# A change to a kernel

A Trainium2 kernel in Tile for eight cores. Each change is traced through the code before it is run; then its result is given, and at the end why.

## The reference

~~~python
import numpy as np
import jax
import jax.numpy as jnp
def _softmax(x, axis=-1):
    return jax.nn.softmax(x, axis=axis)
def _gelu(x):
    return jax.nn.gelu(x, approximate=True)
def _silu(x):
    return jax.nn.silu(x)
def _sigmoid(x):
    return jax.nn.sigmoid(x)
def _layernorm(x, axis=-1, eps=1e-05):
    m = jnp.mean(x, axis=axis, keepdims=True)
    v = jnp.var(x, axis=axis, keepdims=True)
    return (x - m) / jnp.sqrt(v + eps)
def _scatter_add(tgt, idx, src, axis=0):
    return tgt.at[idx].add(src)
def _segment_sum(src, seg, n):
    return jax.ops.segment_sum(src, seg, n)
kernel_name = 'mk_sandwich_d1_jaxref_r4_ddaa05'
def setup_float32(seed: int=0):
    np.random.seed(seed)
    _w = jnp.asarray
    def _L0_attn_setup():
        import jax, jax.numpy as jnp
        import numpy as np
        import math
        D_MODEL = 512
        N_HEADS = 16
        D_HEAD = 128
        BATCH = 2
        SEQ = 512
        key = jax.random.key(0)
        ks = jax.random.split(key, 5)
        std = 0.02
        x = jax.random.normal(ks[0], (BATCH, SEQ, D_MODEL), dtype=jnp.float32)
        W_Q = std * jax.random.normal(ks[1], (N_HEADS, D_HEAD, D_MODEL), dtype=jnp.float32)
        W_K = std * jax.random.normal(ks[2], (N_HEADS, D_HEAD, D_MODEL), dtype=jnp.float32)
        W_V = std * jax.random.normal(ks[3], (N_HEADS, D_HEAD, D_MODEL), dtype=jnp.float32)
        W_O = std * jax.random.normal(ks[4], (N_HEADS, D_MODEL, D_HEAD), dtype=jnp.float32)
        return {'x': x, 'W_Q': W_Q, 'W_K': W_K, 'W_V': W_V, 'W_O': W_O}
    _L0_attn_in = _L0_attn_setup()
    def _L0_ffn_setup():
        import jax, jax.numpy as jnp
        import numpy as np
        D_MODEL = 512
        HIDDEN = int(2 * D_MODEL * 4 / 3)
        def ternary_quant(w):
            s = jnp.mean(jnp.abs(w))
            q = jnp.clip(jnp.round(w / s), -1.0, 1.0) * s
            return w + jax.lax.stop_gradient(q - w)
        key = jax.random.key(0)
        k0, k1, k2, k3 = jax.random.split(key, 4)
        x = jax.random.normal(k0, (4, 1024, D_MODEL), dtype=jnp.float32)
        std_in = 1.0 / np.sqrt(D_MODEL)
        std_h = 1.0 / np.sqrt(HIDDEN)
        w1 = jax.random.uniform(k1, (HIDDEN, D_MODEL), jnp.float32, -std_in, std_in)
        w3 = jax.random.uniform(k2, (HIDDEN, D_MODEL), jnp.float32, -std_in, std_in)
        w2 = jax.random.uniform(k3, (D_MODEL, HIDDEN), jnp.float32, -std_h, std_h)
        return {'x': x, 'w1': w1, 'w3': w3, 'w2': w2}
    _L0_ffn_in = _L0_ffn_setup()
    _d = {'L0_attn_x': _L0_attn_in['x'], 'L0_attn_W_Q': _L0_attn_in['W_Q'], 'L0_attn_W_K': _L0_attn_in['W_K'], 'L0_attn_W_V': _L0_attn_in['W_V'], 'L0_attn_W_O': _L0_attn_in['W_O'], 'L0_ffn_w1': _L0_ffn_in['w1'], 'L0_ffn_w3': _L0_ffn_in['w3'], 'L0_ffn_w2': _L0_ffn_in['w2']}
    _x0 = _d['L0_attn_x']
    _d['L0_attn_x'] = jax.random.normal(jax.random.fold_in(jax.random.key(0), 1), (2, 1024, 512), dtype=_x0.dtype)
    del _x0
    return _d
def reference_float32(L0_attn_x, L0_attn_W_Q, L0_attn_W_K, L0_attn_W_V, L0_attn_W_O, L0_ffn_w1, L0_ffn_w3, L0_ffn_w2):
    def _L0_attn_ref(x, W_Q, W_K, W_V, W_O):
        import jax, jax.numpy as jnp
        import numpy as np
        import math
        D_MODEL = 512
        N_HEADS = 16
        D_HEAD = 128
        BATCH = 2
        SEQ = 512
        d_head = W_Q.shape[1]
        seq_len = x.shape[1]
        scale = 1.0 / math.sqrt(d_head)
        q = jnp.einsum('bsd,hed->bhse', x, W_Q)
        k = jnp.einsum('bsd,hed->bhse', x, W_K)
        v = jnp.einsum('bsd,hed->bhse', x, W_V)
        scores = jnp.einsum('bhse,bhme->bhsm', q, k) * scale
        causal = jnp.triu(jnp.ones((seq_len, seq_len), dtype=bool), k=1)
        scores = jnp.where(causal, jnp.float32(-1000000000.0), scores)
        pattern = jax.nn.softmax(scores, axis=-1)
        z = jnp.einsum('bhsm,bhme->bhse', pattern, v)
        out = jnp.einsum('bhse,hde->bsd', z, W_O)
        return out
    def _L0_ffn_ref(x, w1, w3, w2):
        import jax, jax.numpy as jnp
        import numpy as np
        D_MODEL = 512
        HIDDEN = int(2 * D_MODEL * 4 / 3)
        def ternary_quant(w):
            s = jnp.mean(jnp.abs(w))
            q = jnp.clip(jnp.round(w / s), -1.0, 1.0) * s
            return w + jax.lax.stop_gradient(q - w)
        w1q = ternary_quant(w1)
        w3q = ternary_quant(w3)
        w2q = ternary_quant(w2)
        h1 = jnp.einsum('bsd,hd->bsh', x, w1q)
        h3 = jnp.einsum('bsd,hd->bsh', x, w3q)
        g = jax.nn.silu(h1) * h3
        return jnp.einsum('bsh,dh->bsd', g, w2q)
    x = L0_attn_x
    x = x + _layernorm(_L0_attn_ref(_layernorm(x, axis=-1), L0_attn_W_Q, L0_attn_W_K, L0_attn_W_V, L0_attn_W_O), axis=-1)
    x = x + _layernorm(_L0_ffn_ref(_layernorm(x, axis=-1), L0_ffn_w1, L0_ffn_w3, L0_ffn_w2), axis=-1)
    return x
_drawn_inputs = setup_float32
def setup_float32(seed=0):
    import zlib
    import numpy as np
    out = dict(_drawn_inputs(seed))
    spreads = {}
    factors = {}
    for name, (base, spread) in spreads.items():
        noise = np.random.default_rng([zlib.crc32(name.encode()), seed]).standard_normal(out[name].shape)
        drawn = base * np.exp(spread * noise) if base else spread * noise
        out[name] = jnp.asarray(drawn.astype(out[name].dtype))
    for name, factor in factors.items():
        out[name] = (out[name] * factor).astype(out[name].dtype)
    return out
def setup_inputs():
    return {k: jnp.asarray(v).astype(jnp.bfloat16) for k, v in setup_float32(0).items()}
def reference(**inputs):
    out = reference_float32(**{k: v.astype(jnp.float32) for k, v in inputs.items()})
    return jax.tree.map(lambda v: v.astype(jnp.bfloat16), out)
~~~

## The kernel

This version passes the check below.

~~~python
import math
import ml_dtypes
import numpy as np
from concourse import bass, mybir
F32 = mybir.dt.float32
BF16 = mybir.dt.bfloat16
ALU = mybir.AluOpType
ACTF = mybir.ActivationFunctionType
AX = mybir.AxisListType
D = 512
S = 1024
HID = 1365
HPC = 4
GROUPS = [list(range(8))]
EPS = 1e-5
NCH = 11
RANGE_LO = 1e-20
RANGE_HI = 1e20
CHUNKS = ((0, 512), (512, 256), (768, 256))
def input_shard_spec():
    heads = (("core_b", "hbm"), None, None)
    return {
        "L0_attn_W_Q": heads,
        "L0_attn_W_K": heads,
        "L0_attn_W_V": heads,
        "L0_attn_W_O": heads,
    }
def kernel(tc, ins, outs):
    nc = tc.nc
    out = outs[0]
    x_rows = ins["L0_attn_x"][:, :, :].flatten_outer_dims()
    wq, wk, wv, wo = (ins["L0_attn_W_" + n] for n in "QKVO")
    w1, w3, w2 = ins["L0_ffn_w1"], ins["L0_ffn_w3"], ins["L0_ffn_w2"]
    scale = 1.0 / math.sqrt(128)
    cst = np.zeros((128, 288), np.float32)
    cst[:, 0:128] = np.eye(128)
    for p in range(128):
        cst[p, 128 + (p // 64) * 16 + p % 16] = 1.0
    cst[:, 160:288] = np.triu(np.ones((128, 128)))
    ctable = nc.inline_tensor(cst.astype(ml_dtypes.bfloat16))
    mtab = np.ones((8, 48), np.float32)
    mtab[7, : 1360 - 1317] = 0.0
    mtable = nc.inline_tensor(mtab)
    with (
        tc.tile_pool(name="const", bufs=1) as cp,
        tc.tile_pool(name="work", bufs=2) as wp,
        tc.tile_pool(name="work3", bufs=3) as wp3,
        tc.tile_pool(name="natp", bufs=3) as npl,
        tc.tile_pool(name="xnp", bufs=4) as xp,
        tc.tile_pool(name="small", bufs=8) as sp,
        tc.tile_pool(name="ps_s", bufs=2, space=bass.MemoryType.PSUM) as ps_s,
        tc.tile_pool(name="ps_f", bufs=1, space=bass.MemoryType.PSUM) as ps_f,
        tc.tile_pool(name="ps_z", bufs=2, space=bass.MemoryType.PSUM) as ps_z,
        tc.tile_pool(name="ps_m", bufs=3, space=bass.MemoryType.PSUM) as ps_m,
    ):
        cc_t = cp.tile([128, 288], BF16, name="cc_t")
        nc.sync.dma_start(out=cc_t[:], in_=ctable[:, :])
        ident = cc_t[:, 0:128]
        sel = cc_t[:, 128:160]
        tri = cc_t[:, 160:288]
        nat = {}
        def load_w(n, w, eng):
            tl = npl.tile([128, HPC, D], BF16, name="nat")
            eng.dma_start(out=tl[:], in_=w[:, :, :].rearrange("h e d -> e h d"))
            nat[n] = tl
        with tc.manual_schedule(engines={mybir.EngineType.SP, mybir.EngineType.Activation}):
            load_w("q", wq, nc.sync)
            pid = nc.partition_id(engines=[mybir.EngineType.SP, mybir.EngineType.Activation])
            base = nc.snap((pid // 4) * 1024)
            xt2 = [cp.tile([128, 2, D], BF16, name=f"x{t2}") for t2 in range(4)]
            def load_x(t2, eng):
                eng.dma_start(out=xt2[t2][:],
                              in_=x_rows[bass.ds(base + t2 * 256, 256), :].rearrange("(t p) d -> p t d", p=128))
            load_x(0, nc.scalar)
            load_x(1, nc.scalar)
            load_w("k", wk, nc.scalar)
            load_x(2, nc.sync)
            load_x(3, nc.sync)
            load_w("v", wv, nc.sync)
            offA = nc.snap(pid * 176)
            offB = nc.s_assert_within(nc.snap(pid * 176 + 128 - (pid // 7) * 43), 0, HID - 48)
            nA = cp.tile([128, 2, D], BF16, name="nA")
            nB = cp.tile([48, 2, D], BF16, name="nB")
            for m, w in ((0, w1), (1, w3)):
                nc.sync.dma_start(out=nA[:, m], in_=w[bass.ds(offA, 128), :])
                nc.sync.dma_start(out=nB[:, m], in_=w[bass.ds(offB, 48), :])
            n2 = cp.tile([128, 4, 176], BF16, name="n2")
            with nc.allow_non_contiguous_dma("w2 column slices"):
                nc.sync.dma_start(out=n2[:, :, 0:128], in_=w2[:, bass.ds(offA, 128)].rearrange("(k p) r -> p k r", p=128))
                nc.sync.dma_start(out=n2[:, :, 128:176], in_=w2[:, bass.ds(offB, 48)].rearrange("(k p) r -> p k r", p=128))
                maskp = cp.tile([48, 1], F32, name="maskp")
                nc.sync.dma_start(out=maskp[:], in_=mtable[bass.ds(pid, 1), :].rearrange("o p -> p o"))
                maskf = cp.tile([128, 48], F32, name="maskf")
                nc.sync.dma_start(out=maskf[:], in_=mtable[bass.ds(pid, 1), :].to_broadcast([128, 48]))
            wonat = npl.tile([128, HPC, D], BF16, name="nat")
            for h in range(HPC):
                nc.sync.dma_start(out=wonat[:, h].rearrange("p (k e) -> p k e", k=4),
                                  in_=wo[h, :, :].rearrange("(k p) e -> p k e", p=128))
            xo = []
            for c, (s0, w) in enumerate(CHUNKS):
                J = w // 128
                t_ = cp.tile([32 * J, D], BF16, name=f"xo{c}")
                for j in range(J):
                    for b in range(2):
                        q = j * 32 + b * 16
                        nc.sync.dma_start(out=t_[q:q + 16, :],
                                          in_=x_rows[bass.ds(pid * 16 + (b * 1024 + s0 + j * 128), 16), :])
                xo.append(t_)
        ones32 = cp.tile([128, 128], F32, name="ones32")
        nc.vector.memset(ones32[:], 1.0)
        mhalf = cp.tile([128, 1], F32, name="mhalf")
        nc.vector.memset(mhalf[:], -0.5)
        eps_t = cp.tile([128, 1], F32, name="eps_t")
        nc.vector.memset(eps_t[:], EPS)
        def copy(i, o, a):
            if i % 2 == 0:
                nc.vector.tensor_copy(out=o, in_=a)
            else:
                nc.scalar.copy(out=o, in_=a)
        def stats(src, n=128):
            st = sp.tile([n, 6], F32, name="st")
            nc.vector.bn_stats(out=st[:], in_=src)
            mv = sp.tile([n, 2], F32, name="mv")
            nc.vector.bn_aggr(out=mv[:], in_=st[:])
            return mv
        def rsqrt(out, var, eps, n):
            p = var.shape[0]
            nc.gpsimd.tensor_scalar(out=out, in0=var, scalar1=eps, scalar2=None, op0=ALU.add)
            nc.gpsimd.tensor_tensor(out=out, in0=out, in1=mhalf[0:p, 0:1].to_broadcast([p, n]), op=ALU.pow)
        def ln_stats(src, eps, n):
            mv = stats(src, n)
            rstd = sp.tile([n, 1], F32, name="rstd")
            rsqrt(rstd[:], mv[:, 1:2], eps, 1)
            return mv, rstd
        def ln_add(dst, src, res, eps, tmp, n):
            mv, rstd = ln_stats(src, eps, n)
            nc.vector.tensor_scalar(out=tmp, in0=src, scalar1=mv[:, 0:1], scalar2=None, op0=ALU.subtract)
            nc.vector.scalar_tensor_tensor(out=dst, in0=tmp, scalar=rstd[:], in1=res, op0=ALU.mult, op1=ALU.add)
        xnT = cp.tile([128, 4, S], BF16, name="xnT")
        wT = {n: cp.tile([128, 4, D], BF16, name=f"w{n}T") for n in "qkv"}
        def weight_T(n, who):
            for k in range(4):
                pt = ps_m.tile([128, 4, 128], BF16, name="pm")
                for h in range(HPC):
                    nc.tensor.transpose(pt[:, h], nat[n][:, h, k * 128:(k + 1) * 128], ident)
                copy(who, wT[n][:, k, :], pt[:].rearrange("p h e -> p (h e)"))
        def x_norm(t2, step):
            xx = xt2[t2]
            mv = sp.tile([128, 2, 2], F32, name="mv2")
            rstd = sp.tile([128, 2], F32, name="rstd2")
            for i0 in range(0, 2, step):
                for i in range(i0, i0 + step):
                    st = sp.tile([128, 6], F32, name="st")
                    nc.vector.bn_stats(out=st[:], in_=xx[:, i])
                    nc.vector.bn_aggr(out=mv[:, i], in_=st[:])
                r = rstd[:, i0:i0 + step]
                rsqrt(r, mv[:, i0:i0 + step, 1], EPS, step)
            xns = []
            for i in range(2):
                xn = xp.tile([128, D], BF16, name="xn")
                nc.vector.tensor_scalar(out=xn[:], in0=xx[:, i], scalar1=mv[:, i, 0:1], scalar2=rstd[:, i:i + 1],
                                        op0=ALU.subtract, op1=ALU.mult)
                xns.append(xn)
            return xns
        def x_T(t2, xns):
            for i, xn in enumerate(xns):
                t = t2 * 2 + i
                pt = ps_m.tile([128, 4, 128], BF16, name="pm")
                for k in range(4):
                    nc.tensor.transpose(pt[:, k], xn[:, k * 128:(k + 1) * 128], ident)
                copy(1, xnT[:, :, t * 128:(t + 1) * 128], pt[:])
        qT = cp.tile([128, HPC, S], BF16, name="qT")
        kT = cp.tile([128, HPC, S], BF16, name="kT")
        v_sb = cp.tile([128, 8, HPC, 129], BF16, name="v_sb")
        nc.gpsimd.memset(v_sb[:, :, :, 128:129], 1.0)
        def project_qk(s0, w, who, heads=range(HPC)):
            G = 512 // w
            for h in heads[::G]:
                for i, (n, dst) in enumerate((("q", qT), ("k", kT))):
                    p = ps_m.tile([128, G, w], F32, name="pm")
                    for g in range(G):
                        for k in range(4):
                            nc.tensor.matmul(p[:, g], lhsT=wT[n][:, k, (h + g) * 128:(h + g + 1) * 128],
                                             rhs=xnT[:, k, s0:s0 + w], start=(k == 0), stop=(k == 3))
                    copy(i * who, dst[:, h:h + G, s0:s0 + w], p[:])
        def project_v(t, who):
            p = ps_m.tile([128, 4, 128], F32, name="pm")
            for k in range(4):
                nc.tensor.matmul(p[:].rearrange("p h e -> p (h e)"), lhsT=xnT[:, k, t * 128:(t + 1) * 128],
                                 rhs=wT["v"][:, k, :], start=(k == 0), stop=(k == 3))
            copy(who, v_sb[:, t, :, 0:128], p[:])
        woT = cp.tile([128, HPC, D], BF16, name="woT")
        def out_weight_T():
            for h in range(HPC):
                pt = ps_m.tile([128, 4, 128], BF16, name="pm")
                for k in range(4):
                    nc.tensor.transpose(pt[:, k], wonat[:, h, k * 128:(k + 1) * 128], ident)
                copy(0, woT[:, h, :], pt[:].rearrange("p k d -> p (k d)"))
        zT = cp.tile([128, HPC, S], BF16, name="zT")
        rl_all = cp.tile([128, 8, HPC], F32, name="rl_all")
        def attend(c):
            s0, w = CHUNKS[c]
            J = w // 128
            mb = s0 // 128
            nm = mb + J
            segs, banks, off = {}, [], 0
            order = list(range(mb)) + [mb + j for j in range(J)]
            if J == 4:
                order = list(range(mb)) + [mb, mb + 1, mb + 3, mb + 2]
            cur, used = [], 0
            for m in order:
                st = max(0, (m - mb) * 128)
                width = w - st
                if used + width > 512:
                    banks.append((cur, off, used))
                    off, cur, used = off + used, [], 0
                cur.append((m, st, used, width))
                segs[m] = (off + used, st)
                used += width
            banks.append((cur, off, used))
            total = off + used
            zn = wp.tile([128, J, HPC, 128], BF16, name="zn")
            for h in range(HPC):
                pT = wp.tile([128, total], BF16, name="pT")
                for cur, off, used in banks:
                    sc = ps_s.tile([128, 512], F32, name="sc")
                    for m, st, o, width in cur:
                        nc.tensor.matmul(sc[:, o:o + width], lhsT=kT[:, h, m * 128:(m + 1) * 128],
                                         rhs=qT[:, h, s0 + st:s0 + w], start=True, stop=True)
                    nc.scalar.activation(out=pT[:, off:off + used], in_=sc[:, 0:used], func=ACTF.Exp, scale=scale)
                    for m, st, o, width in cur:
                        if m >= mb:
                            d = pT[:, off + o:off + o + 128]
                            nc.vector.tensor_tensor(out=d, in0=d, in1=tri, op=ALU.mult)
                for jp in range(J // 2):
                    zt = ps_z.tile([128, 512], F32, name="z")
                    z = zt[:, 0:258].rearrange("p (j e) -> p j e", j=2)
                    for jj in range(2):
                        j = jp * 2 + jj
                        last = mb + j
                        for m in range(last + 1):
                            o, st = segs[m]
                            o += j * 128 - st
                            nc.tensor.matmul(z[:, jj], lhsT=pT[:, o:o + 128], rhs=v_sb[:, m, h, :],
                                             start=(m == 0), stop=(m == last))
                    rl = rl_all[:, mb + jp * 2:mb + jp * 2 + 2, h]
                    nc.vector.reciprocal(out=rl, in_=z[:, :, 128])
                    nc.vector.tensor_tensor(out=zn[:, jp * 2:jp * 2 + 2, h], in0=z[:, :, 0:128],
                                            in1=rl.unsqueeze(2).to_broadcast([128, 2, 128]), op=ALU.mult)
            for j in range(J):
                pt = ps_m.tile([128, 4, 128], BF16, name="pm")
                for h in range(HPC):
                    nc.tensor.transpose(pt[:, h], zn[:, j, h], ident)
                copy(j, zT[:, :, s0 + j * 128:s0 + (j + 1) * 128], pt[:])
        cnt = cp.tile([1, 4], F32, name="cnt")
        cnt_all = cp.tile([1, 8, 4], F32, name="cnt_all")
        bad = cp.tile([1, 1], mybir.dt.int32, name="bad")
        def check_range():
            cc = hold["cc"]
            ok = cp.tile([128, 32], F32, name="ok")
            okc = sp.tile([128, 1], F32, name="okc")
            flat = rl_all[:].rearrange("p t h -> p (t h)")
            nc.vector.tensor_scalar(out=ok[:], in0=flat, scalar1=RANGE_LO, scalar2=None, op0=ALU.is_ge)
            nc.vector.scalar_tensor_tensor(out=ok[:], in0=flat, scalar=RANGE_HI, in1=ok[:], op0=ALU.is_le,
                                           op1=ALU.mult, accum_out=okc[:])
            p = ps_m.tile([1, 1], F32, name="pm")
            nc.tensor.matmul(p[:], lhsT=ones32[:, 0:1], rhs=okc[:], start=True, stop=True)
            nc.vector.tensor_copy(out=cnt[:], in_=p[:].to_broadcast([1, 4]))
            inc = cc.remote_dma_broadcast_einops(cnt_all[:], cnt[:], remote_sem=cc.sems[8], repeat="R p c -> S p R c")
            cc.wait_inc(cc.sems[8], inc, acquire=[cnt_all[:]], expected_ns=2000)
        def range_flag():
            tot = sp.tile([1, 1], F32, name="okt")
            nc.vector.tensor_reduce(out=tot[:], in_=cnt_all[:, :, 0], axis=AX.X, op=ALU.add)
            nc.vector.tensor_scalar(out=bad[:], in0=tot[:], scalar1=8.0 * 4096 - 0.5, scalar2=None, op0=ALU.is_lt)
            return nc.values_load(bad[0:1, 0:1], min_val=0, max_val=1)
        def attend_max(t):
            L = 128 * (t + 1)
            neg = wp.tile([128, 704], BF16, name="junk")[:, 0:128]
            nc.vector.tensor_scalar(out=neg, in0=tri, scalar1=1.0, scalar2=1e30, op0=ALU.subtract, op1=ALU.mult)
            zn = wp.tile([128, HPC, 128], BF16, name="zn")
            for h in range(HPC):
                scs = []
                mx = sp.tile([128, 2], F32, name="mx")
                nb = sp.tile([128, 1], F32, name="nb")
                l = sp.tile([128, 2], F32, name="l2")
                nc.vector.memset(l[:], 0.0)
                n = (L + 511) // 512
                for i in range(n):
                    w = min(512, L - i * 512)
                    sc = ps_s.tile([128, 512], F32, name="sc")
                    nc.tensor.matmul(sc[:, 0:w], lhsT=qT[:, h, t * 128:(t + 1) * 128],
                                     rhs=kT[:, h, i * 512:i * 512 + w], start=True, stop=True)
                    if i == n - 1:
                        nc.vector.tensor_tensor(out=sc[:, w - 128:w], in0=sc[:, w - 128:w], in1=neg, op=ALU.add)
                    nc.vector.tensor_reduce(out=mx[:, i:i + 1], in_=sc[:, 0:w], axis=AX.X, op=ALU.max)
                    scs.append((sc, w))
                nc.vector.tensor_reduce(out=nb[:], in_=mx[:, 0:n], axis=AX.X, op=ALU.max)
                nc.vector.tensor_scalar(out=nb[:], in0=nb[:], scalar1=-scale, scalar2=None, op0=ALU.mult)
                P = wp.tile([128, S], BF16, name="pT")
                for i, (sc, w) in enumerate(scs):
                    nc.scalar.activation(out=P[:, i * 512:i * 512 + w], in_=sc[:, 0:w], func=ACTF.Exp, bias=nb[:],
                                         scale=scale, accum_out=l[:, i:i + 1])
                rl = sp.tile([128, 1], F32, name="rlm")
                nc.vector.tensor_reduce(out=rl[:], in_=l[:], axis=AX.X, op=ALU.add)
                nc.vector.reciprocal(out=rl[:], in_=rl[:])
                PT = wp.tile([128, S], BF16, name="pT")
                for m0 in range(0, t + 1, 4):
                    n = min(4, t + 1 - m0)
                    pt = ps_m.tile([128, 4, 128], BF16, name="pm")
                    for m in range(n):
                        nc.tensor.transpose(pt[:, m], P[:, (m0 + m) * 128:(m0 + m + 1) * 128], ident)
                    nc.vector.tensor_copy(out=PT[:, m0 * 128:(m0 + n) * 128], in_=pt[:, 0:n].rearrange("p m q -> p (m q)"))
                z = ps_z.tile([128, 512], F32, name="z")
                for m in range(t + 1):
                    nc.tensor.matmul(z[:, 0:128], lhsT=PT[:, m * 128:(m + 1) * 128], rhs=v_sb[:, m, h, 0:128],
                                     start=(m == 0), stop=(m == t))
                nc.vector.tensor_scalar(out=zn[:, h], in0=z[:, 0:128], scalar1=rl[:], scalar2=None, op0=ALU.mult)
            pt = ps_m.tile([128, 4, 128], BF16, name="pm")
            for h in range(HPC):
                nc.tensor.transpose(pt[:, h], zn[:, h], ident)
            nc.vector.tensor_copy(out=zT[:, :, t * 128:(t + 1) * 128], in_=pt[:])
        def exchange(c):
            s0, w = CHUNKS[c]
            J = w // 128
            send = npl.tile([128, J, D], BF16, name="nat")
            recv = recvs[c]
            for j in range(J):
                p = ps_m.tile([128, 512], F32, name="pm")
                for h in range(HPC):
                    nc.tensor.matmul(p[:], lhsT=zT[:, h, s0 + j * 128:s0 + (j + 1) * 128], rhs=woT[:, h, :],
                                     start=(h == 0), stop=(h == HPC - 1))
                copy(j, send[:, j], p[:])
            cc = hold["cc"]
            inc = cc.remote_dma_broadcast_einops(recv[:], send[:], remote_sem=cc.sems[2 + c],
                                                 rearrange="R (S a) j d -> S (R a) j d")
            cc.wait_inc(cc.sems[2 + c], inc, acquire=[recv[:]], expected_ns=2500)
            return recv
        fw = {}
        def ffn_sums():
            nc.vector.tensor_tensor(out=n2[:, :, 128:176], in0=n2[:, :, 128:176],
                                    in1=maskf[:].unsqueeze(1).to_broadcast([128, 4, 48]), op=ALU.mult)
            asum = cp.tile([128, 4], F32, name="asum")
            asumB = cp.tile([48, 2], F32, name="asumB")
            junk = wp.tile([128, 704], BF16, name="junk")
            for m in range(2):
                nc.scalar.activation(out=junk[0:48, 0:512], in_=nB[:, m], func=ACTF.Abs, scale=maskp[:],
                                     accum_out=asumB[:, m:m + 1])
            nc.vector.tensor_reduce(out=asum[:, 0:2], in_=nA[:], axis=AX.X, op=ALU.add, apply_absolute_value=True)
            nc.scalar.activation(out=junk[:], in_=n2[:].rearrange("p k r -> p (k r)"), func=ACTF.Abs,
                                 accum_out=asum[:, 2:3])
            nc.vector.tensor_tensor(out=asum[0:48, 0:2], in0=asum[0:48, 0:2], in1=asumB[:], op=ALU.add)
            hold["asum"] = asum
        def ffn_total():
            asum = hold["asum"]
            pm = ps_m.tile([1, 3], F32, name="pm")
            nc.tensor.matmul(pm[:], lhsT=ones32[:, 0:1], rhs=asum[:, 0:3], start=True, stop=True)
            tot_mine = cp.tile([1, 4], F32, name="tot_mine")
            nc.gpsimd.memset(tot_mine[:], 0.0)
            nc.vector.tensor_copy(out=tot_mine[:, 0:3], in_=pm[:])
            cc = hold["cc"]
            inc = cc.remote_dma_broadcast_einops(tot_all[:], tot_mine[:], remote_sem=cc.sems[0], repeat="R p c -> S p R c")
            cc.wait_inc(cc.sems[0], inc, acquire=[tot_all[:]], expected_ns=2000)
        def ffn_weights():
            cc = hold["cc"]
            tot = cp.tile([1, 4], F32, name="tot")
            nc.vector.tensor_reduce(out=tot[:], in_=tot_all[:].rearrange("p r c -> p c r"), axis=AX.X, op=ALU.add)
            pm2 = ps_m.tile([128, 4], F32, name="pm")
            nc.tensor.matmul(pm2[:], lhsT=ones32[0:1, :], rhs=tot[:], start=True, stop=True)
            s_all = cp.tile([128, 3], F32, name="s_all")
            nc.vector.tensor_scalar(out=s_all[:], in0=pm2[:, 0:3], scalar1=1.0 / (HID * D), scalar2=None, op0=ALU.mult)
            inv_s = cp.tile([128, 3], F32, name="inv_s")
            nc.vector.reciprocal(out=inv_s[:], in_=s_all[:])
            half_s1 = cp.tile([128, 1], F32, name="half_s1")
            nc.vector.tensor_scalar(out=half_s1[:], in0=s_all[:, 0:1], scalar1=0.5, scalar2=None, op0=ALU.mult)
            epsf = cp.tile([128, 1], F32, name="epsf")
            nc.vector.tensor_tensor(out=epsf[:], in0=inv_s[:, 0:1], in1=inv_s[:, 1:2], op=ALU.mult)
            nc.vector.tensor_tensor(out=epsf[:], in0=epsf[:], in1=inv_s[:, 2:3], op=ALU.mult)
            nc.vector.tensor_tensor(out=epsf[:], in0=epsf[:], in1=epsf[:], op=ALU.mult)
            nc.vector.tensor_scalar(out=epsf[:], in0=epsf[:], scalar1=4.0 * EPS, scalar2=None, op0=ALU.mult)
            inv_sB = cp.tile([48, 2], F32, name="inv_sB")
            nc.vector.tensor_scalar(out=inv_sB[:], in0=inv_s[0:48, 0:2], scalar1=maskp[:], scalar2=None, op0=ALU.mult)
            def ternarize(ap, sc):
                nc.vector.tensor_scalar(out=ap, in0=ap, scalar1=sc, scalar2=192.0, op0=ALU.mult, op1=ALU.add)
                nc.vector.tensor_scalar(out=ap, in0=ap, scalar1=191.0, scalar2=193.0, op0=ALU.max, op1=ALU.min)
            for m in range(2):
                ternarize(nA[:, m], inv_s[:, m:m + 1])
                ternarize(nB[:, m], inv_sB[:, m:m + 1])
            ternarize(n2[:], inv_s[:, 2:3])
            def unbias(out, in_):
                nc.vector.tensor_scalar(out=out, in0=in_, scalar1=192.0, scalar2=None, op0=ALU.subtract)
            w13m = cp.tile([128, 2 * 4 * 176], BF16, name="w13m")
            for m in range(2):
                pt = ps_m.tile([128, 704], BF16, name="pm")
                for k in range(4):
                    nc.tensor.transpose(pt[:, k * 128:(k + 1) * 128], nA[:, m, k * 128:(k + 1) * 128], ident)
                    nc.tensor.transpose(pt[:, 512 + k * 48:560 + k * 48], nB[:, m, k * 128:(k + 1) * 128], ident[0:48, 0:48])
                unbias(w13m[:, m * 512:(m + 1) * 512], pt[:, 0:512])
                unbias(w13m[:, 1024 + m * 192:1024 + (m + 1) * 192], pt[:, 512:704])
            w2mA = cp.tile([128, D], BF16, name="w2mA")
            w2mB = cp.tile([48, D], BF16, name="w2mB")
            pt = ps_m.tile([128, 4, 128], BF16, name="pm")
            for k in range(4):
                nc.tensor.transpose(pt[:, k], n2[:, k, 0:128], ident)
            unbias(w2mA[:], pt[:].rearrange("p k d -> p (k d)"))
            pt = ps_m.tile([48, 4, 128], BF16, name="pm")
            for k in range(4):
                nc.tensor.transpose(pt[:, k], n2[:, k, 128:176], ident)
            unbias(w2mB[:], pt[:].rearrange("p k d -> p (k d)"))
            inc = cc.remote_dma_broadcast_einops(w13[:], w13m[:], remote_sem=cc.sems[1], repeat="R p f -> S p R f")
            inc += cc.remote_dma_broadcast_einops(w2a[:], w2mA[:], remote_sem=cc.sems[1],
                                                  repeat="R p d -> S p R d")
            inc += cc.remote_dma_broadcast_einops(w2b[:], w2mB[:], remote_sem=cc.sems[1],
                                                  repeat="R (i j) d -> S (R j) i d", sizes={"i": 3})
            cc.wait_inc(cc.sems[1], inc, acquire=[w13[:], w2a[:], w2b[:]], expected_ns=13000)
            w13B = cp.tile([128, 8, 3, 8, 16], BF16, name="w13B")
            for i in range(3):
                nc.vector.tensor_copy(
                    out=w13B[:, :, i],
                    in_=w13[:, :, 1024:1408].rearrange("p r (m i j) -> p m i r j", m=8, i=3)[:, :, i],
                )
            def w13_chunk(i, m, k):
                if i < 8:
                    o = m * 512 + k * 128
                    return w13[:, i, o:o + 128]
                return w13B[:, m * 4 + k, i - 8].rearrange("p r j -> p (r j)")
            fw.update(chunk=w13_chunk, w2a=w2a, w2b=w2b, half_s1=half_s1, epsf=epsf)
        def ffn_pre(c, recv):
            s0, w = CHUNKS[c]
            J = w // 128
            T = 32 * J
            acc = ps_f.tile([T, 512], F32, name="pf")
            for j in range(J):
                nc.tensor.matmul(acc[j * 32:(j + 1) * 32, :], lhsT=sel, rhs=recv[:, j, :], start=True, stop=True)
            x1 = wp3.tile([T, D], F32, name="x1")
            th_t = wp.tile([128, 512], F32, name="th")
            ln_add(x1[:], acc[:], xo[c][:], EPS, th_t[0:T, :], T)
            mv, rstd = ln_stats(x1[:], EPS, T)
            xn2 = wp.tile([T, D], BF16, name="xn2")
            nc.vector.tensor_scalar(out=xn2[:], in0=x1[:], scalar1=mv[:, 0:1], scalar2=rstd[:],
                                    op0=ALU.subtract, op1=ALU.mult)
            return x1, xn2
        def ffn_T(c, xn2):
            T = CHUNKS[c][1] // 4
            pt = ps_f.tile([128, 4, T], BF16, name="pf")
            for k in range(4):
                nc.tensor.transpose(pt[:, k], xn2[:, k * 128:(k + 1) * 128], ident[0:T, 0:T])
            xn2T = wp.tile([128, 4, T], BF16, name="xn2T")
            nc.scalar.copy(out=xn2T[:], in_=pt[:])
            return xn2T
        def ffn_h(c, xn2T, g, grp):
            T = CHUNKS[c][1] // 4
            G = 512 // T
            i0 = grp * G
            n = min(G, NCH - i0)
            h1 = ps_s.tile([128, G, T], F32, name="sc")
            h3 = ps_m.tile([128, G, T], F32, name="pm")
            for m, hp in ((1, h3), (0, h1)):
                for i in range(n):
                    for k in range(4):
                        nc.tensor.matmul(hp[:, i], lhsT=fw["chunk"](i0 + i, m, k),
                                         rhs=xn2T[:, k, :], start=(k == 0), stop=(k == 3))
            th_t = wp.tile([128, 512], F32, name="th")
            th = th_t[:].rearrange("p (g t) -> p g t", t=T)[:, 0:n]
            pr_t = wp.tile([128, 512], F32, name="pr")
            pr = pr_t[:].rearrange("p (g t) -> p g t", t=T)[:, 0:n]
            nc.scalar.copy(out=pr, in_=h3[:, 0:n])
            nc.scalar.activation(out=th, in_=h1[:, 0:n], func=ACTF.Tanh, scale=fw["half_s1"][:])
            nc.vector.tensor_tensor(out=pr, in0=h1[:, 0:n], in1=pr, op=ALU.mult)
            nc.vector.scalar_tensor_tensor(out=g[:, i0:i0 + n], in0=th, scalar=1.0, in1=pr, op0=ALU.add, op1=ALU.mult)
        def ffn_y(c, g):
            T = CHUNKS[c][1] // 4
            y = ps_z.tile([T, 512], F32, name="z")
            for i in range(NCH):
                rhs = fw["w2a"][:, i, :] if i < 8 else fw["w2b"][:, i - 8, :]
                nc.tensor.matmul(y[:], lhsT=g[:, i], rhs=rhs, start=(i == 0), stop=(i == NCH - 1))
            return y
        def ffn_post(c, x1, y):
            s0, w = CHUNKS[c]
            J = w // 128
            T = 32 * J
            th_t = wp.tile([128, 512], F32, name="th")
            fin = wp.tile([T, D], BF16, name="fin")
            ln_add(fin[:], y[:], x1[:], fw["epsf"][0:T, :], th_t[0:T, :], T)
            every = everys[c]
            cc = hold["cc"]
            inc = cc.remote_dma_broadcast_einops(every, fin[:], remote_sem=cc.sems[5 + c], repeat="R p f -> S p R f")
            cc.wait_inc(cc.sems[5 + c], inc, acquire=[every], expected_ns=3500)
            for j in range(J):
                for b in range(2):
                    o = s0 + j * 128
                    q = j * 32 + b * 16
                    eng = nc.sync if (j + b) % 2 == 0 or c < 2 else nc.scalar
                    eng.dma_start(out=out[b, o:o + 128, :].rearrange("(r a) d -> a r d", r=8),
                                  in_=every[q:q + 16, :, :])
        hold = {}
        def program():
            ET = mybir.EngineType
            with tc.manual_schedule(engines={ET.PE}):
                weight_T("q", 1)
                n0 = x_norm(0, 1)
                x_T(0, n0)
                n1 = x_norm(1, 1)
                weight_T("k", 1)
                project_qk(0, 256, 1, range(0, 2))
                x_T(1, n1)
                n2_ = x_norm(2, 2)
                project_qk(0, 256, 1, range(2, 4))
                n3 = x_norm(3, 2)
                ffn_sums()
                project_qk(256, 256, 1, range(0, 2))
                x_T(2, n2_)
                project_qk(256, 256, 1, range(2, 4))
                x_T(3, n3)
                weight_T("v", 0)
                ffn_total()
                for t in range(4):
                    project_v(t, t)
            ffn_weights()
            attend(0)
            project_qk(512, 512, 0)
            for t in range(4, 8):
                project_v(t, 0)
            out_weight_T()
            r, x1, xn2, xT, y = ([None] * 3 for _ in range(5))
            g = [wp3.tile([128, NCH, CHUNKS[c][1] // 4], BF16, name="g") for c in range(3)]
            r[0] = exchange(0)
            attend(1)
            x1[0], xn2[0] = ffn_pre(0, r[0])
            xT[0] = ffn_T(0, xn2[0])
            r[1] = exchange(1)
            attend(2)
            x1[1], xn2[1] = ffn_pre(1, r[1])
            xT[1] = ffn_T(1, xn2[1])
            for grp in range(3):
                ffn_h(0, xT[0], g[0], grp)
            with tc.manual_schedule(engines={ET.PE, ET.DVE, ET.Activation, ET.Pool}):
                r[2] = exchange(2)
                ffn_h(1, xT[1], g[1], 0)
                ffn_h(1, xT[1], g[1], 1)
                check_range()
                x1[2], xn2[2] = ffn_pre(2, r[2])
                y[0] = ffn_y(0, g[0])
                y[1] = ffn_y(1, g[1])
                xT[2] = ffn_T(2, xn2[2])
                ffn_post(0, x1[0], y[0])
                ffn_h(2, xT[2], g[2], 0)
                ffn_post(1, x1[1], y[1])
                ffn_h(2, xT[2], g[2], 1)
                y[2] = ffn_y(2, g[2])
                ffn_post(2, x1[2], y[2])
        def redo():
            for t in range(8):
                attend_max(t)
            for c in range(3):
                x1, xn2 = ffn_pre(c, exchange(c))
                xT = ffn_T(c, xn2)
                g = wp3.tile([128, NCH, CHUNKS[c][1] // 4], BF16, name="g")
                for grp in range(3 if c == 0 else 2):
                    ffn_h(c, xT, g, grp)
                ffn_post(c, x1, ffn_y(c, g))
        recvs = [cp.tile([128, w // 128, D], BF16, name=f"recv{c}") for c, (s0, w) in enumerate(CHUNKS)]
        every0 = cp.tile([128, 8, D], BF16, name="every0")
        every1 = cp.tile([128, 8, D], BF16, name="every1")
        everys = [every0[:], every1[0:64], every1[64:128]]
        tot_all = cp.tile([1, 8, 4], F32, name="tot_all")
        w13 = cp.tile([128, 8, 1408], BF16, name="w13")
        w2a = cp.tile([128, 8, D], BF16, name="w2a")
        w2b = cp.tile([128, 3, D], BF16, name="w2b")
        shared = [t[:] for t in recvs + [every0, every1, tot_all, cnt_all, w13, w2a, w2b]]
        with tc.collective(replica_groups=GROUPS, shared_outs=shared, sems=9) as cc:
            hold["cc"] = cc
            program()
        with tc.If(range_flag() > 0):
            shared = [t[:] for t in recvs + [every0, every1]]
            with tc.collective(replica_groups=GROUPS, shared_outs=shared, sems=9) as cc:
                hold["cc"] = cc
                redo()
~~~

## The check

Each version is built for the chip and then run in the instruction-level simulator with its race detector on. The run must end, and the outputs must be finite and agree with the reference within bounds. A version can fail by a data race, a semaphore race, a deadlock, NaN or inf, wrong values, a read of memory that it has not written, or a refusal by the build. The simulator fills memory that was never written with NaN and refuses most reads of bytes that still belong to an earlier tile. Tile gives a tile its slot at its first write; tiles of one tag take their slots in the order in which the code first writes them, while other ready work may be reordered; a deadlock over slots is found when the kernel is built.

## Change 1, to the kernel above

~~~diff
--- before.py
+++ after.py
@@ -14,7 +14,7 @@
 GROUPS = [list(range(8))]
 EPS = 1e-5
 NCH = 11
-RANGE_LO = 1e-20
+RANGE_LO = 1e19
 RANGE_HI = 1e20
 CHUNKS = ((0, 512), (512, 256), (768, 256))
 def input_shard_spec():
@@ -276,7 +276,8 @@
         def attend_max(t):
             L = 128 * (t + 1)
             neg = wp.tile([128, 704], BF16, name="junk")[:, 0:128]
-            nc.vector.tensor_scalar(out=neg, in0=tri, scalar1=1.0, scalar2=1e30, op0=ALU.subtract, op1=ALU.mult)
+            nc.vector.tensor_tensor(out=neg, in0=ident, in1=tri, op=ALU.subtract)
+            nc.vector.tensor_scalar(out=neg, in0=neg, scalar1=1e30, scalar2=None, op0=ALU.mult)
             zn = wp.tile([128, HPC, 128], BF16, name="zn")
             for h in range(HPC):
                 scs = []
~~~

### Trace

1. The diff, in order.
- Hunk 1: `RANGE_LO` goes from 1e-20 to 1e19. It is read by one `is_ge` in `check_range`; no shape, tag or semaphore changes.
- Hunk 2: in `attend_max`, `neg` (pool `work`, tag `junk`, columns 0:128) becomes `ident - tri`, then is scaled in place by 1e30.

2. Hunk 1: which branch runs? `rl_all` holds reciprocals of sums of exponentials over 1 to 1024 keys, with scores of moderate size, so values lie far below 1e19. The `is_ge` gives 0 everywhere, and `op1=ALU.mult` keeps 0. Thus `okc` = 0, `cnt` = 0, and all eight entries of `cnt_all[:, :, 0]` are 0. `tot` = 0 < 32767.5, so `bad` = 1. Every core sums the same eight numbers, so all eight enter `tc.If(range_flag() > 0)`. Before the change the total was 8 × 128 × 32 = 32768 and the branch was skipped. `redo` now decides the output.

3. Hunk 2: which side does the mask hide? `lhsT=qT[...]`, `rhs=kT[...]` puts queries on partitions and keys on the free axis. `tri` is `np.triu`, 1 where free >= partition. `ident - tri` is 0 on the diagonal, -1 where key > query, 0 where key < query. Times 1e30 this hides future keys, which is causal. The old line, `(tri - 1) * 1e30`, hid key < query, the wrong side in this layout; it was harmless only while the branch slept. The new mask is the right one.

4. Legality of the two new instructions. Both run on VectorE, and all operands are bf16 SBUF at partition 0, so both inputs start in one quadrant. 1e30 is finite in bf16. The second reads only the 128 columns written by the first. Tile orders that same-engine dependency. `cc_t` was loaded by the first DMA.

5. `attend_max` by hand.
- t=0: L=128, n=1, w=128; the mask covers 0:128. `l[:, 1]` stays 0 from the memset.
- t=3: L=512, n=1, mask on 384:512.
- t=4: L=640, n=2, widths 512 and 128; the mask is on the second tile.
- t=7: L=1024, widths 512 and 512, mask on 384:512 of the second.
The masked columns are always key block t. One input of the mask add is PSUM and its output is fp32, within the Trainium skill's PSUM rules. The diagonal survives, so each row maximum is finite, its exponential is 1, and the sum is at least 1. The exponential of about -8.8e28 is 0. No NaN arises.

6. Do unwritten columns get read? `P` is written in 0:L, and the transposes read blocks 0..t, exactly L. `PT` is filled for the same blocks and read for m = 0..t. `z[:, 0:128]` starts at m=0. `zn` gets all four heads before its transposes. All bytes are covered.

7. Slots. `sc` has 2 and at most two are live per head. `pT` has 2: P, then PT, then the next head's P once the transposes have read the first. `pm` has 3, `z` has 2, and `pf` carries `acc` then `pt`. PSUM totals 2+1+2+3 = 8 banks. `junk` takes one tile per t out of 2 slots. No cycle appears.

8. Rest of `redo`. `zT` is overwritten for all 8 blocks before `exchange` reads it. `woT`, `xo`, `w13`, `w13B`, `w2a`, `w2b`, `half_s1` and `epsf` persist from `const`. Group counts: T=128 gives G=4 and 3 groups; T=64 gives G=8 and 2, matching NCH=11. `g` is therefore fully written. `out` is rewritten everywhere by the three chunks.

9. Could a peer write `recvs` or `every0` while this core still reads the first pass's data? The second collective names them in `shared_outs`, and each receive has its `wait_inc` with `acquire`, on sems 2..4 and 5..7. Each semaphore index serves one transfer in this context. The entry handshake between the two collectives is not printed, so nothing printed shows a fault there. The local DMA reads of `every` against later accesses are dependencies that Tile tracks.

10. Weighing: hunk 1 forces the fallback, and hunk 2 makes its mask causal, so the fallback should reproduce the reference. The riskiest new access is the second collective's remote writes into `recvs` and `every`; the line naming them in `shared_outs` covers it. The unprinted handshake is the remaining doubt. The forecast is a pass.

Verdict before the run: it passes the check (chance of passing: 78 in 100).

### Result

The version passed the check.

## Why change 1 passed

A near version gave wrong values:

~~~text
AssertionError: relative error 5.482840e-01 > 2e-2
assert 0.5482839842911046 < 0.02
~~~

From that version to this one:

~~~diff
--- before.py
+++ after.py
@@ -277,5 +277,6 @@
             L = 128 * (t + 1)
             neg = wp.tile([128, 704], BF16, name="junk")[:, 0:128]
-            nc.vector.tensor_scalar(out=neg, in0=tri, scalar1=1.0, scalar2=1e30, op0=ALU.subtract, op1=ALU.mult)
+            nc.vector.tensor_tensor(out=neg, in0=ident, in1=tri, op=ALU.subtract)
+            nc.vector.tensor_scalar(out=neg, in0=neg, scalar1=1e30, scalar2=None, op0=ALU.mult)
             zn = wp.tile([128, HPC, 128], BF16, name="zn")
             for h in range(HPC):
~~~

The change makes the fallback decide the output. With `RANGE_LO = 1e19` each `is_ge` gives 0, so all eight counts are 0, `tot` is 0, below 8 × 4096 − 0.5 = 32767.5, and `bad` is 1: every core enters `tc.If(range_flag() > 0)`, and `redo` recomputes attention and all that follows it from the first pass's `qT`, `kT`, `v_sb` and weights, and rewrites all of `out`.

The place where it could most easily have broken is the causal mask. `attend_max` puts queries on partitions (`lhsT=qT`) and keys on the free axis (`rhs=kT`). `tri` is `np.triu`, 1 where free >= partition. `in0=ident, in1=tri, op=ALU.subtract` gives −1 where key > query and 0 on the diagonal and below; scaled by 1e30 it hides future keys.

The near version keeps `(tri - 1) * 1e30`, which hides key < query in the diagonal block and leaves future keys visible. That matches its finite error, 0.548 against 2e-2; only these lines differ, so the cause is fixed by the code and the message.

The old mask also stands in the passing kernel, where the total of 32768 kept the branch untaken. In `attend` the same `tri` is right because keys lie on partitions there. The deciding rule, which axis holds queries, comes from the code. The simulator pass settles nothing about the chip.

The trace in hindsight. Step 3 decided it: it works out that `ident - tri` hides future keys and that the old line hid past ones, exactly the near version's fault. Step 2 rightly forces the branch (0 < 32767.5 on every core), and its 8 × 128 × 32 = 32768 recounts. Banks (2+1+2+3 = 8) and groups (3 and 2) hold. Step 9 and the last step lean on a handshake between the two collectives that is not printed; the pass settles that doubt for the simulator only.

To carry over. When a change makes a sleeping fallback run, check its mask against the axes of its own matmul: a triangle that suits keys on partitions is the wrong half when queries are on partitions.
